# A change to a kernel

A Trainium2 kernel in raw Bass. Each change is traced through the code before it is run; then its result is given, and at the end why.

## The inputs

The reference program's inputs, by name, type and shape:

~~~text
L0_attn_inp: float32 [1, 1024, 256]
L0_attn_rms_w: float32 [256]
L0_attn_w_qkv: float32 [256, 6144]
L0_attn_k_pos: float32 [32, 64, 64]
L0_attn_v_pos: float32 [32, 64, 64]
L0_attn_kc_w: float32 [32, 64, 64, 64]
L0_attn_kc_b: float32 [32, 64]
L0_attn_vc_w: float32 [32, 64, 64, 64]
L0_attn_vc_b: float32 [32, 64]
L0_attn_mem_kv: float32 [2, 32, 4, 64]
L0_attn_w_comb: float32 [256, 96]
L0_attn_b_comb: float32 [96]
L0_attn_w_out: float32 [2048, 256]
L0_ffn_w1: float32 [1024, 256]
L0_ffn_b1: float32 [1024]
L0_ffn_w2: float32 [256, 1024]
L0_ffn_b2: float32 [256]
~~~

## The kernel

This version passes the check below. Parts that the changes do not touch are left out, as marked.

~~~python
from contextlib import ExitStack
import concourse.bass as bass
from concourse import mybir
F32 = mybir.dt.float32
F32R = mybir.dt.float32r
ALU = mybir.AluOpType
ACT = mybir.ActivationFunctionType
AX = mybir.AxisListType
P = 128
S, DIM, H, DH = 1024, 256, 32, 64
W = 128
KW = W + 64
CBS = 64
NB = S // CBS
T = S // P
KT = DIM // P
NP = H // 2
DFF = 1024
FT = DFF // P
SCALE = DH ** -0.5
NEG = -1e30
LN_EPS, RMS_EPS, Q_EPS = 1e-5, 1.1920929e-07, 1e-8
WARM, WARM_HALF, WARM_SPLIT = 23, 2, 3
ROUND = 1.5 * 2 ** 23
PRO_ITEMS = ["k0", "k1", "v0", "v1", "q0", "q1", "g0", "g1"]
FFN_ITEMS = [f"h{g}_{f}" for g in range(2) for f in range(FT)]
FFN_OUT = [f"f{g}_{j}" for g in range(2) for j in range(2)]
ORDER = PRO_ITEMS + [x for g in range(2) for x in FFN_ITEMS[g * FT:(g + 1) * FT] + FFN_OUT[g * 2:g * 2 + 2]]
RING0 = len(ORDER)
PAIR_ITEMS = ["k0", "k1", "v0", "v1", "q0", "q1", "t0", "t1", "c0", "c1", "y0", "y1", "y2", "y3"]
LAST_ITEMS = ["c0", "c1", "y0", "y1", "y2", "y3"]
RING_PER_PAIR = len(PAIR_ITEMS)
assert RING0 % 2 == 0 and all(int(x[-1]) % 2 == n % 2 for n, x in enumerate(ORDER))
def layer(nc, inp, rms_w, proj_d, pos_d, conv_d, bias_d, w_comb, b_comb, w_out, w1_d, b1, w2_d, b2, out):
    with ExitStack() as ctx:
        def sb(name, shape, dtype=F32, at=ctx):
            return at.enter_context(nc.sbuf_tensor(name, shape, dtype))
        def sem(name):
            return ctx.enter_context(nc.semaphore(name))
# ... lines 40 to 44 left out
        pos_T = sb("pos_T", [P, NP, 2, CBS])
# ... lines 46 to 60 left out
        k_T = [sb("k_T0", [P, S]), kqv1[:, 0]]
# ... lines 62 to 64 left out
        kvb = sb("kvb", [P, CBS, 64])
# ... lines 66 to 122 left out
        bank = [ctx.enter_context(nc.psum_tensor(f"bank{n}", [P, 512], F32)) for n in range(8)]
        ring, p_conv, p_sim, p_pt, p_o = bank[0:2], bank[2], bank[3:5], [bank[5], bank[7]], bank[6]
# ... lines 125 to 132 left out
        pos0_in, comb_in, comb_split = sem("pos0_in"), sem("comb_in"), sem("comb_split")
        proj_in = [sem(f"proj_in{s}") for s in range(2)]
        conv_in = [[sem(f"conv_in{s}_{m}") for m in range(4)] for s in range(2)]
        bias_in = [sem(f"bias_in{s}") for s in range(2)]
        outw_in = [sem(f"outw_in{s}") for s in range(2)]
        consts = sem("consts")
        xr_ready, xn_ready = sem("xr_ready"), sem("xn_ready")
        rt_in, rt_out = sem("rt_in"), sem("rt_out")
        dch = sem("dch")
        pch = sem("pch")
        wabs, wsum, wtot, wq_ready, wt_ready = sem("wabs"), sem("wsum"), sem("wtot"), sem("wq_ready"), sem("wt_ready")
        b2_added = sem("b2_added")
        glog, gexp, gates = sem("glog"), sem("gexp"), sem("gates")
        filled = [sem(f"ring_filled{n}") for n in range(2)]
        emptied = [sem(f"ring_emptied{n}") for n in range(2)]
        bd2_ready, bd_ready, conv_done, conv_evac = sem("bd2_ready"), sem("bd_ready"), sem("conv_done"), sem("conv_evac")
        csT_done, csT_evac = sem("csT_done"), sem("csT_evac")
        sel_done, ckcv, csim_done = sem("sel_done"), sem("ckcv"), sem("csim_done")
        csim_read, cs_ready, ce_ready, pc_ready = sem("csim_read"), sem("cs_ready"), sem("ce_ready"), sem("pc_ready")
        w_split = sem("w_split")
        xt_done, xh_ready, x_split = sem("xt_done"), sem("xh_ready"), [sem(f"x_split{n}") for n in range(2)]
        xn_h_ready, gh_ready, g_split = sem("xn_h_ready"), sem("gh_ready"), sem("g_split")
        xnt_done, xn_split = sem("xnt_done"), [sem(f"xn_split{n}") for n in range(2)]
        vt_done, vt_out = [sem(f"vt_done{n}") for n in range(2)], sem("vt_out")
        cchain, lchain = sem("cchain"), sem("lchain")
        sim_done, sim_read, exp_done = sem("sim_done"), sem("sim_read"), sem("exp_done")
        r_ready, p_ready, pt_done, pt_evac = sem("r_ready"), sem("p_ready"), sem("pt_done"), sem("pt_evac")
        pv_done, o_evac = sem("pv_done"), sem("o_evac")
        comp_done, oh_ready, ow_split = sem("comp_done"), sem("oh_ready"), sem("ow_split")
        step_begun, split_begun = sem("step_begun"), sem("split_begun")
        stored = sem("stored")
        FREE_EXP, FREE_PT, FREE_PV, FREE_BANK = 4, 4, 4, 1
        def wait_filled(eng, k):
            eng.wait_ge(filled[k % 2], k // 2 + 1)
        def pro(name):
            return ORDER.index(name)
        class Pair:
            def __init__(self, i, s):
                self.i, self.s, self.p = i, s, i * 2 + s
                self.nxt = None if s == -1 else (1 - s)
                self.nxt_use = i + s
            def ordinal(self, name, items=PAIR_ITEMS):
                return self.p * (RING_PER_PAIR // 2) + (RING0 // 2 + items.index(name) // 2 + 1)
        def ring_wait_free(pe, b, ordinal):
            pe.wait_ge(emptied[b], ordinal - 1)
        block = ctx.enter_context(nc.Block())
        @block.sync
        def _(sp):
            def load_proj(q, s):
                sp.dma_start(proj_w[s][:], proj_d[bass.ds(q, 1)].rearrange("a c k j n -> (a c) k j n")).then_inc(proj_in[s], 16)
            def load_conv(q, s):
                src = conv_d[bass.ds(q, 1)].rearrange("a c t n -> (a c) t n")
                for m in range(4):
                    sp.dma_start(conv_w[s][:, 16 * m:16 * m + 16], src[:, 16 * m:16 * m + 16]).then_inc(conv_in[s][m], 16)
            def load_bias(q, s):
                sp.dma_start(conv_b[s][0:64], bias_d[bass.ds(q, 1)].rearrange("a r n -> (a r) n")).then_inc(bias_in[s], 16)
            def load_outw(q, s):
                sp.dma_start(out_w[s][:], w_out[bass.ds(q * P, P)]).then_inc(outw_in[s], 16)
# ... lines 191 to 193 left out
            load_proj(0, 0)
            sp.dma_start(pos_T[:, 0:1], pos_d[:, 0:1]).then_inc(pos0_in, 16)
            sp.dma_start(w1_s, w1_d).then_inc(w12_in, 16)
            sp.dma_start(w2_s, w2_d).then_inc(w12_in, 16)
# ... lines 198 to 201 left out
            load_conv(0, 0)
            sp.dma_start(pos_T[:, 1:], pos_d[:, 1:]).then_inc(pos_in, 16)
            sp.wait_ge(consts, 1)
            load_bias(0, 0)
# ... lines 206 to 208 left out
            load_outw(1, 1)
            sp.wait_ge(conv_evac, 1)
            load_conv(2, 0)
            load_bias(2, 0)
            sp.wait_ge(filled[1], pro("f1_1") // 2 + 1)
            load_conv(1, 1)
            def pair(i, s):
                p = i * 2 + s
                sp.wait_ge(filled[1], p * (RING_PER_PAIR // 2) + (RING0 // 2 - 4))
                load_proj(p + 2, s)
                if p:
                    sp.wait_ge(conv_evac, p + 1)
                    load_conv(p + 2, s)
                    load_bias(p + 2, s)
                sp.wait_ge(filled[1], p * (RING_PER_PAIR // 2) + (RING0 // 2 + RING_PER_PAIR // 2))
                load_outw(p + 2, s)
# ... lines 225 to 227 left out
            for m in range(4):
                sp.wait_ge(emptied[m % 2], (NP - 1) * (RING_PER_PAIR // 2) + (RING0 // 2 + LAST_ITEMS.index(f"y{m}") // 2 + 1))
                sp.dma_start(out[0, 256 * m:256 * m + 256].rearrange("(b p) c -> p b c", p=P),
                             acc[:, 2 * m:2 * m + 2]).then_inc(stored, 16)
            sp.wait_ge(stored, 64)
        @block.gpsimd
        def _(pool):
            n = [0]
            def link(ins):
                n[0] += 1
                ins.then_inc(pch, 1)
                pool.wait_ge(pch, n[0])
# ... lines 240 to 248 left out
            def split_weights(slot, use, q):
                split_high(slot, use, 0)
                split_high(slot, use, 1)
                if q == 0:
                    pool.wait_ge(xr_ready, T)
                split_low(slot, q, 0)
                split_low(slot, q, 1)
            def split_high(slot, use, kt):
                if kt == 0:
                    pool.wait_ge(proj_in[slot], (use + 1) * 16)
                    pool.sem_inc(split_begun, 1)
                pool.tensor_copy(out=pw_h[:, kt], in_=proj_w[slot][:, kt]).then_inc(w_split, 1)
            def split_low(slot, q, kt):
                pool.wait_ge(w_split, q * 4 + (kt + 2))
                pool.tensor_tensor(out=pw_l[:, kt], in0=proj_w[slot][:, kt], in1=pw_h[:, kt], op=ALU.subtract).then_inc(w_split, 1)
                if kt == KT - 1:
                    pool.wait_ge(w_split, q * 4 + 4)
# ... lines 266 to 277 left out
            built = [0]
            def build(kv, half):
                c = slice(512 * half, 512 * half + 512)
                for h in range(2):
                    r = slice(64 * h, 64 * h + 64)
                    src = (k_T[0] if kv == 0 else v_T)[r, c].rearrange("p (n t) -> p t n", t=CBS)
                    pos = pos_T[r, 0, kv].unsqueeze(2).broadcast_to([64, CBS, NB // 2])
                    o = 32 * kv + 16 * h + NB // 2 * half
                    built[0] += 1
                    pool.tensor_tensor(out=kvb[r, :, o:o + NB // 2], in0=src, in1=pos, op=ALU.add).then_inc(bd_ready, 1)
                    pool.wait_ge(bd_ready, built[0])
            pool.wait_ge(pos0_in, 16)
            for kv, name in enumerate(("k", "v")):
                for half in range(2):
                    pool.wait_ge(emptied[half], pro(f"{name}{half}") // 2 + 1)
                    build(kv, half)
            pool.wait_ge(wq_ready, 3)
# ... lines 295 to 297 left out
            for m in range(4):
                pool.tensor_tensor(out=acc[:, 2 * m:2 * m + 2], in0=acc[:, 2 * m:2 * m + 2], in1=b2b, op=ALU.add).then_inc(b2_added, 1)
            pool.wait_ge(b2_added, 4)
            pool.wait_ge(filled[1], pro("q1") // 2 + 1)
# ... lines 302 to 323 left out
            link(pool.tensor_copy(out=cv_bd[:], in_=cv_f[:]))
            pool.tensor_copy(out=pc_T[:].rearrange("p (b n) -> p b n", b=T), in_=cv_f[:].unsqueeze(1).broadcast_to([P, T, P])).then_inc(consts, 1)
            pool.wait_ge(pos_in, 16)
            for b in range(2):
# ... lines 328 to 330 left out
            def pair(i, s, prep, split):
                pr = Pair(i, s)
                def scale(b):
                    lo = 0 if b else 64
                    pool.wait_ge(r_ready, pr.p * T + (b + 1))
                    pool.tensor_tensor(out=prob[:, b % 4, :, lo:KW], in0=prob[:, b % 4, :, lo:KW],
                                       in1=rloc[:, b].unsqueeze(2).broadcast_to([P, 2, KW - lo]), op=ALU.mult).then_inc(p_ready, 1)
                scale(0)
                scale(1)
                if pr.p == NP - 1:
                    scale(2)
                    scale(3)
                pool.wait_ge(outw_in[s], (i + 1) * 16)
                pool.wait_ge(filled[1], pr.p * (RING_PER_PAIR // 2) + RING0 // 2)
                pool.tensor_copy(out=ow_h[:], in_=out_w[s][:]).then_inc(ow_split, 1)
                pool.wait_ge(ow_split, pr.p * 2 + 1)
                pool.tensor_tensor(out=ow_l[:], in0=out_w[s][:], in1=ow_h[:], op=ALU.subtract).then_inc(ow_split, 1)
                if pr.p < NP - 1:
                    scale(2)
                    scale(3)
                scale(4)
                scale(5)
                if split:
                    pool.wait_ge(filled[1], pr.ordinal("q1"))
                    split_high(s, i + 1, 0)
                    split_high(s, i + 1, 1)
                scale(6)
                scale(7)
                if split:
                    split_low(s, pr.p + 2, 0)
                    split_low(s, pr.p + 2, 1)
            for i in range(NP // 2 - 1):
                pair(i, 0, True, True)
# ... lines 364 to 367 left out
        def _(pe):
            def item_pro(name, fn):
                k = pro(name)
                if k >= 2:
                    pe.wait_ge(emptied[k % 2], k // 2)
                fn(ring[k % 2]).then_inc(filled[k % 2], 1)
            def tr4(blocks):
                def f(ps):
                    for j, a in enumerate(blocks):
                        w = a.shape[0]
                        last = pe.transpose(ps[:, j * w:(j + 1) * w], a, ident[0:w, 0:w])
                    return last
                return f
            def project(j, half):
                def f(ps):
                    parts = [(w, x, kt) for kt in range(KT) for w, x in ((pw_h, xr_h), (pw_l, xr_h), (pw_h, xr_l))]
                    for n, (w, x, kt) in enumerate(parts):
                        last = pe.matmul(ps[:], w[:, kt, j, :], x[:, kt, half * 512:half * 512 + 512],
                                         start=(n == 0), stop=(n == len(parts) - 1))
                    return last
                return f
            def v_back(to, done):
                for j in range(T):
                    for h in range(2):
                        d = slice(64 * h, 64 * h + 64)
                        last = pe.transpose(to[h][:, 64 * j:64 * j + 64], v_T[d, j * P:(j + 1) * P], ident[d, d])
                        if j == T - 1:
                            last.then_inc(done[h], 1)
            def conv(slot, use, t0, t1):
                for t in range(t0, t1):
                    if t == t0 or t % 16 == 0:
                        pe.wait_ge(conv_in[slot][t // 16], (use + 1) * 16)
                    for kv in range(2):
                        g = 64 * (t % 2) + 32 * kv
                        last = pe.matmul(p_conv[g:g + 32, 0:64], kvb[:, t, 32 * kv:32 * kv + 32],
                                         conv_w[slot][:, t, 64 * kv:64 * kv + 64],
                                         start=(t < 2), stop=(t >= CBS - 2), skip_group_check=True,
                                         tile_position=(0, g))
                return last
            def sims(p, s, step):
                if p + step:
                    pe.wait_ge(sim_read, p * T + 2 * step)
                for b in (2 * step, 2 * step + 1):
                    for sub in range(2):
                        q = b * P + 64 * sub
                        for h in range(2):
                            r = slice(64 * h, 64 * h + 64)
                            keys = k_T[s][r, q - W:q + 64] if b else k_T[s][r, 0:P]
                            if b + sub == 0:
                                keys = k_T[s][r, 0:64].unsqueeze(1).broadcast_to([64, 2, 64])
                            to = p_sim[h][64 * sub:64 * sub + 64, (b % 2) * 256 + (0 if b else 64):(b % 2) * 256 + KW]
                            if b + sub == 0:
                                to = to.rearrange("p (a n) -> p a n", a=2)
                            last = pe.matmul(to, q_T[s][r, q:q + 64], keys, start=True, stop=True, skip_group_check=True)
                    last.then_inc(sim_done, 1)
            pe.wait_ge(consts, 2)
            def warm(n):
                for _ in range(n):
                    pe.matmul(p_pt[1][:, 0:P], ident[:], ident[:], start=True, stop=True)
# ... lines 427 to 442 left out
            for b in range(2):
                pe.wait_ge(emptied[b], pro(f"v{b}") // 2 + 1)
            v_back(p_sim, vt_done)
            pe.wait_ge(comb_split, 2)
            def gate_logits(g):
                def f(ps):
                    for j in range(4):
                        parts = [(x, w, kt) for kt in range(KT) for x, w in ((xr_h, wc_h), (xr_h, wc_l), (xr_l, wc_h))]
                        for n, (x, w, kt) in enumerate(parts):
                            last = pe.matmul(ps[:, j * 96:(j + 1) * 96], x[:, kt, (4 * g + j) * P:(4 * g + j + 1) * P], w[:, kt],
                                             start=(n == 0), stop=(n == len(parts) - 1))
                    return last
                return f
# ... lines 456 to 465 left out
                    def f(ps, g=g, ft=ft):
                        for kt in range(KT):
                            for x in (xn_h, xn_l):
                                last = pe.matmul(ps[:], w1_T[:, kt, ft * P:(ft + 1) * P], x[:, kt, g * 512:g * 512 + 512],
                                                 start=(kt == 0 and x is xn_h), stop=(kt == KT - 1 and x is xn_l))
                        return last
# ... lines 472 to 488 left out
                    def f(ps, g=g, j=j):
                        for m in range(2):
                            for ft in range(FT):
                                if g == j == m == 0 and ft % 4 == 0:
                                    pe.wait_ge(wt_ready, 3 + ft // 4)
                                if j == m == 0:
                                    pe.wait_ge(g_split, FT * g + ft + 1)
                                for x in (g_h, g_l):
                                    last = pe.matmul(ps[:, m * DIM:(m + 1) * DIM], x[:, ft, (2 * j + m) * P:(2 * j + m + 1) * P],
                                                     w2_T[:, ft], start=(ft == 0 and x is g_h), stop=(ft == FT - 1 and x is g_l))
                        return last
                    item_pro(f"f{g}_{j}", f)
            def pair(i, s, prep):
# ... lines 502 to 505 left out
                def item(name, fn):
                    b = int(name[1]) % 2
                    ring_wait_free(pe, b, pr.ordinal(name, PAIR_ITEMS if prep else LAST_ITEMS))
                    fn(ring[b]).then_inc(filled[b], 1)
                def turn_probs(step, p=p):
                    pe.wait_ge(pt_evac, p * T + (2 * step + FREE_BANK))
                    for b in (2 * step, 2 * step + 1):
                        pe.wait_ge(p_ready, p * T + (b + 1))
                        for h in range(2):
                            for c in range(0 if b else 1, 2):
                                for sub in range(2):
                                    q = slice(64 * sub, 64 * sub + 64)
                                    n = 256 * c + 128 * (b % 2) + 64 * h
                                    f = ((b % 4) * 2 + h) * 256 + 64 * (1 - sub) + W * c
                                    last = pe.transpose(p_pt[sub][:, n:n + 64], prob_pad[q, f:f + P], ident[q, q])
                        last.then_inc(pt_done, 1)
# ... lines 522 to 535 left out
                def comp_turn():
                    pe.wait_ge(pc_ready, p + 1)
                    for b in range(2):
                        ring_wait_free(pe, b, pr.ordinal(f"c{b}", PAIR_ITEMS if prep else LAST_ITEMS))
                    for j in range(T):
                        for sub in range(2):
                            q = slice(64 * sub, 64 * sub + 64)
                            last = pe.transpose(ring[sub][0:96, 64 * j:64 * j + 64],
                                                c_p[q, j].rearrange("p a n -> p (a n)").bitcast(F32), ident[q, q])
                            if j == T - 1:
                                last.then_inc(filled[sub], 1)
                def comp_out(half):
                    if half == 0:
                        for b in range(2):
                            pe.wait_ge(emptied[b], pr.ordinal(f"c{b}", PAIR_ITEMS if prep else LAST_ITEMS))
                    elif prep:
                        pe.wait_ge(o_evac, p * 2 + (1 + FREE_BANK))
                    pe.matmul(o_bank[half][:].rearrange("p (b s n) -> p b s n", b=4, s=2), cv_bd[:],
                              pc_T[:].rearrange("p (s b n) -> p b s n", s=2, b=T)[:, 4 * half:4 * half + 4],
                              start=(half == 1 and prep), stop=(half == 0 or not prep), skip_group_check=True).then_inc(comp_done, 1)
                def y(j):
                    half = j // 2
                    def f(ps):
                        for m in range(2):
                            c = (2 * (j % 2) + m) * P
                            for n, (x, w) in enumerate(((o_h, ow_h), (o_h, ow_l), (o_l, ow_h))):
                                last = pe.matmul(ps[:, m * DIM:(m + 1) * DIM], x[:, half, c:c + P], w[:], start=(n == 0), stop=(n == 2))
                        return last
                    pe.wait_ge(o_evac, p * 2 + (half + 1 + FREE_BANK))
                    pe.wait_ge(ow_split, p * 2 + 2)
                    item(f"y{j}", f)
                def select(p):
                    pe.wait_ge(conv_evac, p + 1)
                    for h in range(2):
                        pe.matmul(ck_ps[64 * h:64 * h + 64, 16 * h:16 * h + 16], conv_s[:], sel[:, 16 * h:16 * h + 16],
                                  start=True, stop=True, skip_group_check=True)
                    pe.matmul(cv_ps, sel_v[:].rearrange("p a b -> p (a b)"), conv_s[:], start=True, stop=True,
                              skip_group_check=True).then_inc(sel_done, 1)
# ... lines 574 to 602 left out
                for g in range(4):
                    last = pe.matmul(cst_ps[32 * g:32 * g + 32], ck_bd[:], q_T[s][:, g * 256:(g + 1) * 256],
                                     start=True, stop=True, skip_group_check=True)
                last.then_inc(csT_done, 1)
                sims(p, s, 1)
                pe.wait_ge(csT_evac, p + 1)
                for j in range(2):
                    last = pe.transpose(p_conv[:, 256 + j * P:256 + (j + 1) * P], cs_T[:, j * P:(j + 1) * P], ident[:])
                last.then_inc(csim_done, 1)
                item("v0", project(2, 0))
                item("v1", project(2, 1))
                turn_probs(0)
                sims(p, s, 2)
                item("q0", project(0, 0))
                item("q1", project(0, 1))
                pe.wait_ge(bd2_ready, p * 8 + 8)
                pe.wait_ge(csim_read, p + 1)
                conv(nx, pr.nxt_use, 0, 16)
                for half in range(2):
                    pe.wait_ge(emptied[half], pr.ordinal(f"v{half}"))
                    ring_wait_free(pe, half, pr.ordinal(f"t{half}"))
                v_back(ring, filled)
                turn_probs(1)
                sims(p, s, 3)
                pv(0)
                pv(1)
                comp_turn()
                turn_probs(2)
                sims(p + 1, nx, 0)
                comp_out(0)
                conv(nx, pr.nxt_use, 16, 40)
# ... lines 634 to 639 left out
                if ahead:
                    conv(nx, pr.nxt_use, 40, CBS).then_inc(conv_done, 1)
                pv(2)
                pv(3)
# ... lines 644 to 647 left out
                else:
                    conv(nx, pr.nxt_use, 40, CBS).then_inc(conv_done, 1)
                y(2)
                y(3)
# ... lines 652 to 658 left out
        def _(act):
            def item_pro(name):
                k = pro(name)
                assert k % 2 == 0
                act.wait_ge(filled[0], k // 2 + 1)
                return ring[0]
            def take(name, slot, ps):
                if name == "k0":
                    return act.copy(k_T[slot][:, 0:512], ps[:])
                if name == "v0":
                    return act.copy(v_T[:, 0:512], ps[:])
                if name == "q0":
                    return act.mul(q_T[slot][:, 0:512], ps[:], SCALE)
                if name == "t0":
                    return act.copy(v_tok[slot][:, :, 0:64], ps[:].rearrange("p (b n) -> p b n", b=T))
                return act.copy(pc_T[0:96, 0:512], ps[0:96, :])
            def load_table(func):
                act.activation(unused[:, 0:1], unused[:, 1:2], func)
# ... lines 677 to 690 left out
            def abs_sums(n, w_s, halves=(0, 1)):
                act.wait_ge(w12_in, 32)
                for half in halves:
                    part = w_s[:, half:half + 1] if n == 0 else w_s[:, 4 * half:4 * half + 4]
                    if n + half:
                        act.wait_ge(wabs, 2 * n + half)
                    act.activation(w_abs.rearrange("p (a b) -> p a b", a=part.shape[1]), part, ACT.Abs,
                                   accum_out=wstat[:, 4 + 2 * n + half:5 + 2 * n + half]).then_inc(wabs, 1)
            abs_sums(0, w1_s, (0,))
            take("k0", 0, item_pro("k0")).then_inc(emptied[0], 1)
            abs_sums(0, w1_s, (1,))
            take("v0", 0, item_pro("v0")).then_inc(emptied[0], 1)
            abs_sums(1, w2_s)
            take("q0", 0, item_pro("q0")).then_inc(emptied[0], 1)
            def layer_normed(b):
                act.activation(xc[:, b], xr[:, b], ACT.Copy, scale=stat[:, 5, b:b + 1]).then_inc(xn_ready, 1)
# ... lines 707 to 712 left out
            ps = item_pro("g0")
            act.copy(sig[:, 0:4].rearrange("p b n -> p (b n)"), ps[:, 0:384]).then_inc(emptied[0], 1)
            for half in range(2):
                for kt in range(KT):
# ... lines 717 to 719 left out
            def cast(n, w_T, w_s):
                act.wait_ge(wq_ready, n + 1)
                act.activation(w_T, w_s, ACT.Copy, bias=-ROUND).then_inc(wt_ready, 1)
            def cast_w1(n):
                cast(n, w1_T[:, :, 512 * n:512 * n + 512], w1_s[:, :, 512 * n:512 * n + 512])
            def cast_w2(half):
                cast(2, w2_T[:, 4 * half:4 * half + 4], w2_s[:, 4 * half:4 * half + 4])
            cast_w1(0)
            act.wait_ge(small_in, 48)
            for g in range(2):
                for ft in range(FT):
# ... lines 731 to 733 left out
                    if n == 2:
                        act.wait_ge(bd_ready, 8)
                    if n >= 4:
                        act.wait_ge(g_split, n - 3)
                    act.activation(g_f[ft % 4], ring[k % 2][:], ACT.Gelu, bias=b1_c[:, ft:ft + 1]).then_inc(emptied[k % 2], 1)
                    if ft % 2 == 0:
                        act.wait_ge(emptied[0], k // 2 + 1)
                        act.copy(g_h[:, ft], g_f[ft % 4]).then_inc(gh_ready, 1)
                    if n == 1:
# ... lines 743 to 754 left out
            def exps(p, b):
                lo = 0 if b else 64
                act.wait_ge(sim_read, p * T + (b + 1))
                act.wait_ge(pt_done, p * T + (b + 1))
                for h in range(2):
                    act.activation(prob[:, b % 4, h, lo:KW], s_neg[:, b % 2, h, lo:KW], ACT.Exp, bias=ncol[:, b, h:h + 1],
                                   scale=-1.0, accum_out=lsum[:, b, h:h + 1]).then_inc(exp_done, 1)
            def pair(i, s, prep):
                pr = Pair(i, s)
                p = pr.p
                def evac(name):
                    act.wait_ge(filled[0], pr.ordinal(name, PAIR_ITEMS if prep else LAST_ITEMS))
                    take(name, s if name == "c0" else pr.nxt, ring[0]).then_inc(emptied[0], 1)
                def turned(step, p=p):
                    act.wait_ge(pt_done, p * T + (2 * step + 2 + FREE_PT))
                    act.wait_ge(pv_done, p * T + (2 * step - 2 + FREE_PV))
                    lo = 0 if step else 128
                    for sub in range(1 if step == 3 or (step == 2 and prep) else 2):
                        act.copy(turned_pt[step % 2][:, sub, lo:], p_pt[sub][:, lo:]).then_inc(pt_evac, 1)
                o_bank = [p_o, p_o if prep else p_conv]
                def o_high(half):
                    act.wait_ge(comp_done, p * 2 + half + 1)
                    act.wait_ge(pv_done, p * T + (4 * half + 4 + FREE_PV))
                    act.copy(o_h[:, half], o_bank[half][:]).then_inc(oh_ready, 1)
                def built(n):
                    act.wait_ge(bd2_ready, p * 8 + 2 * n)
                def second_half(name):
                    act.wait_ge(filled[1], pr.ordinal(name))
                    if name == "k1":
                        built(2)
                        last = act.copy(k_T[pr.nxt][:, 512:1024], ring[1][:])
                    elif name == "v1":
                        built(4)
                        last = act.copy(v_T[:, 512:1024], ring[1][:])
                    else:
                        last = act.mul(q_T[pr.nxt][:, 512:1024], ring[1][:], SCALE)
                    last.then_inc(emptied[1], 1)
                if not prep:
                    exps(p, 4)
                    exps(p, 5)
                    turned(1)
                    act.wait_ge(csT_done, p + 1)
                    act.copy(cs_T[:], cst_ps).then_inc(csT_evac, 1)
                    exps(p, 6)
                    exps(p, 7)
                    act.wait_ge(cs_ready, p + 1)
                    act.activation(c_e[:], c_s[:], ACT.Exp).then_inc(ce_ready, 1)
                    turned(2)
                    turned(3)
                    evac("c0")
                    o_high(0)
                    o_high(1)
                    return
                built(1)
                evac("k0")
                act.wait_ge(csT_done, p + 1)
                act.copy(cs_T[:], cst_ps).then_inc(csT_evac, 1)
                second_half("k1")
                exps(p, 2)
                exps(p, 3)
                built(3)
                evac("v0")
                turned(0)
                second_half("v1")
                act.wait_ge(cs_ready, p + 1)
                act.activation(c_e[:], c_s[:], ACT.Exp).then_inc(ce_ready, 1)
                evac("q0")
                exps(p, 4)
                second_half("q1")
                exps(p, 5)
                evac("t0")
                turned(1)
                exps(p, 6)
                exps(p, 7)
                evac("c0")
                turned(2)
# ... lines 831 to 849 left out
        def _(dve):
            n = [0]
            def link(ins):
                n[0] += 1
                ins.then_inc(dch, 1)
                dve.wait_ge(dch, n[0])
            def item_pro(name):
                k = pro(name)
                dve.wait_ge(filled[k % 2], k // 2 + 1)
                return ring[k % 2]
            def bn_stats(b0, b1):
                for b in range(b0, b1):
                    if b % 2 == 0:
                        dve.wait_ge(x_in[b // 2], 16)
                    last = dve.bn_stats(out=bn[:, b], in_=acc[:, b])
                return last
            def col(n, h):
                return stat[:, n, 4 * h:4 * h + 4]
            def var_eps(h):
                for b in range(4 * h, 4 * h + 4):
                    last = dve.bn_aggr(out=mv[:, b], in_=bn[:, b])
                link(last)
                dve.tensor_scalar(col(2, h), mv[:, 4 * h:4 * h + 4, 1], LN_EPS, None, ALU.add).then_inc(rt_in, 1)
            def mean_square(h):
                dve.wait_ge(rt_out, 2 * h + 1)
                link(dve.reciprocal(col(6, h), col(4, h)))
                link(dve.tensor_tensor(out=col(0, h), in0=col(6, h), in1=col(6, h), op=ALU.mult))
                link(dve.tensor_tensor(out=col(1, h), in0=col(0, h), in1=mv[:, 4 * h:4 * h + 4, 1], op=ALU.mult))
                dve.tensor_scalar(col(3, h), col(1, h), RMS_EPS, None, ALU.add).then_inc(rt_in, 1)
            def both_scales(h):
                dve.wait_ge(rt_out, 2 * h + 2)
                link(dve.reciprocal(col(7, h), col(5, h)))
                link(dve.tensor_tensor(out=col(0, h), in0=col(7, h), in1=col(6, h), op=ALU.mult))
            def normed(b):
                dve.tensor_scalar(xr[:, b], acc[:, b], mv[:, b, 0:1], stat[:, 0, b:b + 1], ALU.subtract, ALU.mult).then_inc(xr_ready, 1)
# ... lines 885 to 899 left out
            def take(name, slot, ps):
                if name == "k1":
                    return dve.tensor_copy(k_T[slot][:, 512:1024], ps[:])
                if name == "v1":
                    return dve.tensor_copy(v_T[:, 512:1024], ps[:])
                if name == "q1":
                    return dve.tensor_scalar(q_T[slot][:, 512:1024], ps[:], SCALE, None, ALU.mult)
                if name == "t1":
                    return dve.tensor_copy(v_tok[slot][:, :, 64:128], ps[:].rearrange("p (b n) -> p b n", b=T))
                return dve.tensor_copy(pc_T[0:96, 512:1024], ps[0:96, :])
            def build(q, kv, half, ps):
                for h in range(2):
                    r = slice(64 * h, 64 * h + 64)
                    pos = pos_T[r, q, kv].unsqueeze(2).broadcast_to([64, CBS, NB // 2])
                    c = 32 * kv + 16 * h + NB // 2 * half
                    dve.tensor_tensor(out=kvb[r, :, c:c + NB // 2], in0=ps[r, :].rearrange("p (n t) -> p t n", t=CBS),
                                      in1=pos, op=ALU.add).then_inc(bd2_ready, 1)
            dve.wait_ge(rms_in, 16)
            for half in range(2):
                for kt in range(KT):
                    n_q = 2 * half + kt
                    c = slice(512 * half, 512 * half + 512)
                    dve.wait_ge(xh_ready, n_q + 1)
                    dve.scalar_tensor_tensor(out=xr_l[:, kt, c], in0=xq[n_q][:], scalar=rms_c[:, kt:kt + 1], in1=xr_h[:, kt, c],
                                             op0=ALU.mult, op1=ALU.subtract).then_inc(x_split[half], 1)
            def prep0(name):
                ps = item_pro(name)
                take(name, 0, ps).then_inc(emptied[1], 1)
            prep0("k1")
            prep0("v1")
            dve.wait_ge(wabs, 4)
            for j in range(2):
                dve.tensor_tensor(out=wstat[:, j:j + 1], in0=wstat[:, 4 + 2 * j:5 + 2 * j], in1=wstat[:, 5 + 2 * j:6 + 2 * j],
                                  op=ALU.add).then_inc(wsum, 1)
            prep0("q1")
            dve.wait_ge(vt_done[1], 1)
# ... lines 936 to 939 left out
            def ternary(n_w, w_s):
                link(dve.tensor_scalar(w_s, w_s, wstat[:, 8 + n_w:9 + n_w], 1.0, ALU.mult, ALU.min))
                dve.tensor_scalar(w_s, w_s, -1.0, ROUND, ALU.max, ALU.add).then_inc(wq_ready, 1)
            ternary(0, w1_s[:, :, 0:512])
            for half in range(2):
# ... lines 945 to 951 left out
            ps = item_pro("g1")
            dve.tensor_copy(sig[:, 4:8].rearrange("p b n -> p (b n)"), ps[:, 0:384]).then_inc(emptied[1], 1)
            ternary(1, w2_s)
            dve.wait_ge(small_in, 48)
            def conv_out(q, slot, use):
                dve.wait_ge(conv_done, q + 1)
                dve.wait_ge(bias_in[slot], (use + 1) * 16)
                dve.tensor_tensor(out=conv_s[:], in0=p_conv[:, 0:64], in1=conv_b[slot][:], op=ALU.add).then_inc(conv_evac, 1)
            def scores(p, b):
                lo = 0 if b else 64
                dve.wait_ge(sim_done, p * T + (b // 2 * 2 + 2))
                dve.wait_ge(exp_done, (p * T + b) * 2 + 2)
                dve.sem_inc(step_begun, 1)
                for h in range(2):
                    ins = dve.tensor_tensor_reduce(
                        out=s_neg[:, b % 2, h, lo:KW], in0=p_sim[h][:, (b % 2) * 256 + lo:(b % 2) * 256 + KW],
                        in1=mask_l[:, 1 if b else 0, lo:], scale=-1.0, scalar=-NEG * 2, op0=ALU.add, op1=ALU.min,
                        accum_out=ncol[:, b, h:h + 1])
                ins.then_inc(sim_read, 1)
            for g in range(2):
                for ft in range(FT):
                    n_h = FT * g + ft
                    dve.wait_ge(emptied[ft % 2], pro(f"h{g}_{ft}") // 2 + 1)
                    if ft % 2:
                        link(dve.tensor_copy(g_h[:, ft], g_f[ft % 4]))
# ... lines 977 to 979 left out
                    if n_h == 3:
                        for b in range(2):
                            dve.wait_ge(emptied[b], pro(f"g{b}") // 2 + 1)
                        dve.tensor_tensor(out=sig[:], in0=sig[:], in1=bc_r[:].unsqueeze(1).broadcast_to([P, T, 3 * H]),
                                          op=ALU.add).then_inc(glog, 1)
                if g == 0:
                    dve.wait_ge(gexp, 2)
# ... lines 987 to 994 left out
                for j in range(2):
                    ps = item_pro(f"f{g}_{j}")
                    a = acc[:, 4 * g + 2 * j:4 * g + 2 * j + 2].rearrange("p b c -> p (b c)")
                    dve.tensor_tensor(out=a, in0=a, in1=ps[:], op=ALU.add).then_inc(emptied[pro(f"f{g}_{j}") % 2], 1)
                if g == 0:
                    link(dve.reciprocal(sig[:, 4:8], sig[:, 4:8]))
                    sg = sig[:].rearrange("p b (q h k) -> p q b h k", h=2, k=3)
                    dve.tensor_tensor(out=gate[:, :, 0], in0=sg[:, :, :, :, 0], in1=sg[:, :, :, :, 1], op=ALU.add).then_inc(gates, 1)
                    dve.tensor_copy(gate[:, :, 1], sg[:, :, :, :, 2]).then_inc(gates, 1)
            dve.wait_ge(gates, 2)
            CCHAIN = 8
            scaled = [0]
            def pair(i, s, prep):
                pr = Pair(i, s)
                p = pr.p
                c = [0]
                def link_c(ins):
                    c[0] += 1
                    ins.then_inc(cchain, 1)
                    dve.wait_ge(cchain, p * CCHAIN + c[0])
                def build_from(name):
                    b = int(name[1])
                    dve.wait_ge(filled[b], pr.ordinal(name))
                    build(p + 1, int(name[0] == "v"), b, ring[b])
                def evac(name):
                    dve.wait_ge(filled[1], pr.ordinal(name, PAIR_ITEMS if prep else LAST_ITEMS))
                    take(name, s if name == "c1" else pr.nxt, ring[1]).then_inc(emptied[1], 1)
                o_bank = [p_o, p_o if prep else p_conv]
                def row_scale(b, n=1, p=p):
                    scaled[0] += 1
                    dve.wait_ge(exp_done, (p * T + b + n - 1) * 2 + (2 + FREE_EXP))
                    dve.reciprocal(rinv[:, b:b + n], lsum[:, b:b + n]).then_inc(lchain, 1)
                    dve.wait_ge(lchain, scaled[0])
                    dve.tensor_tensor(out=rloc[:, b:b + n], in0=rinv[:, b:b + n], in1=gate[:, p, 0, b:b + n],
                                      op=ALU.mult).then_inc(r_ready, n)
                def y_add(j, pr=pr, items=PAIR_ITEMS if prep else LAST_ITEMS):
                    dve.wait_ge(filled[j % 2], pr.ordinal(f"y{j}", items))
                    a = acc[:, 2 * j:2 * j + 2].rearrange("p b c -> p (b c)")
                    dve.tensor_tensor(out=a, in0=a, in1=ring[j % 2][:], op=ALU.add).then_inc(emptied[j % 2], 1)
                def o_low(half):
                    dve.wait_ge(oh_ready, p * 2 + half + 1)
                    dve.tensor_tensor(out=o_l[:, half], in0=o_bank[half][:], in1=o_h[:, half], op=ALU.subtract).then_inc(o_evac, 1)
                def turned_back(step):
                    dve.wait_ge(pt_done, p * T + (2 * step + 2 + FREE_PT))
                    dve.wait_ge(pv_done, p * T + (2 * step - 2 + FREE_PV))
                    dve.tensor_copy(turned_pt[step % 2][:, 1], p_pt[1][:]).then_inc(pt_evac, 1)
                if not prep:
# ... lines 1042 to 1054 left out
                    dve.wait_ge(csim_done, p + 1)
                    dve.tensor_tensor(out=c_s[:], in0=csim_ps, in1=mask_c[:].unsqueeze(2).broadcast_to([P, T, 2, NB]), op=ALU.add).then_inc(csim_read, 1)
                    dve.wait_ge(csim_read, p + 1)
                    cs2 = c_s[:].rearrange("p b h n -> p (b h) n")
                    link_c(dve.tensor_reduce(c_m[:], cs2, AX.X, ALU.max))
                    dve.tensor_tensor(out=cs2, in0=cs2, in1=c_m[:].unsqueeze(2).broadcast_to([P, 2 * T, NB]), op=ALU.subtract).then_inc(cs_ready, 1)
                    row_scale(6, 2)
                    y_add(3, Pair(i, 0), PAIR_ITEMS)
# ... lines 1063 to 1071 left out
                    turned_back(3)
                    evac("c1")
                    o_low(0)
                    o_low(1)
                    for j in range(4):
                        y_add(j)
                    return
                dve.wait_ge(sel_done, p + 1)
                for h in range(2):
                    dve.tensor_copy(ck_bd[64 * h:64 * h + 64, 16 * h:16 * h + 16], ck_ps[64 * h:64 * h + 64, 16 * h:16 * h + 16])
                link_c(dve.tensor_tensor(out=cv_f[0:96].rearrange("p (h o) -> p h o", h=2), in0=cv_ps.unsqueeze(1).broadcast_to([96, 2, DH]),
                                         in1=block_m[0:96], op=ALU.mult))
                link_c(dve.tensor_copy(cv_bd[0:96], cv_f[0:96]))
                dve.tensor_tensor(out=cv_bd[64:96], in0=cv_f[64:96], in1=cv_bd[64:96], op=ALU.subtract).then_inc(ckcv, 1)
                row_scale(0, 2)
                build_from("k0")
                build_from("k1")
                scores(p, 2)
                scores(p, 3)
                dve.wait_ge(csim_done, p + 1)
                dve.tensor_tensor(out=c_s[:], in0=csim_ps, in1=mask_c[:].unsqueeze(2).broadcast_to([P, T, 2, NB]), op=ALU.add).then_inc(csim_read, 1)
                build_from("v0")
                build_from("v1")
                dve.wait_ge(csim_read, p + 1)
                cs2 = c_s[:].rearrange("p b h n -> p (b h) n")
                link_c(dve.tensor_reduce(c_m[:], cs2, AX.X, ALU.max))
                dve.tensor_tensor(out=cs2, in0=cs2, in1=c_m[:].unsqueeze(2).broadcast_to([P, 2 * T, NB]), op=ALU.subtract).then_inc(cs_ready, 1)
                row_scale(2, 2)
                scores(p, 4)
                scores(p, 5)
                dve.wait_ge(ce_ready, p + 1)
                ce2 = c_e[:].rearrange("p b h n -> p (b h) n")
# ... lines 1104 to 1143 left out
_INS = ["x", "rms", "proj", "pos", "conv", "bias", "L0_attn_w_comb", "L0_attn_b_comb",
# ... lines 1145 to 1149 left out
    pos = _np.stack([a["L0_attn_k_pos"], a["L0_attn_v_pos"]])
# ... lines 1151 to 1163 left out
def kernel(**inputs):
# ... lines 1165 to 1170 left out
    data = laid_out(inputs)
    for name in _INS:
        a = _np.ascontiguousarray(data[name])
        arrays[f"in_{name}_dram"] = a
        args.append(nc.dram_tensor(f"in_{name}_dram", a.shape, _mybir.dt.from_np(a.dtype), kind="ExternalInput").ap())
    args.append(nc.dram_tensor("out_0_dram", (1, S, DIM), F32, kind="ExternalOutput").ap())
# ... lines 1177 to 1180 left out
~~~

## The check

Each version is built for the chip and then run in the instruction-level simulator with its race detector on. The run must end, and the outputs must be finite and agree with the reference within bounds. A version can fail by a data race, a semaphore race, a deadlock, NaN or inf, wrong values, a read of memory that it has not written, or a refusal by the build. The simulator fills memory that was never written with NaN and refuses most reads of bytes that still belong to an earlier tile.

## Change 1, to the kernel above

~~~diff
--- before.py
+++ after.py
@@ -145,7 +145,7 @@
         glog, gexp, gates = sem("glog"), sem("gexp"), sem("gates")
         filled = [sem(f"ring_filled{n}") for n in range(2)]
         emptied = [sem(f"ring_emptied{n}") for n in range(2)]
-        bd2_ready, bd_ready, conv_done, conv_evac = sem("bd2_ready"), sem("bd_ready"), sem("conv_done"), sem("conv_evac")
+        kb_ready, vb_ready, bd_ready, conv_done, conv_evac = sem("kb_ready"), sem("vb_ready"), sem("bd_ready"), sem("conv_done"), sem("conv_evac")
         csT_done, csT_evac = sem("csT_done"), sem("csT_evac")
         sel_done, ckcv, csim_done = sem("sel_done"), sem("ckcv"), sem("csim_done")
         csim_read, cs_ready, ce_ready, pc_ready = sem("csim_read"), sem("cs_ready"), sem("ce_ready"), sem("pc_ready")
@@ -345,6 +345,17 @@
                 pool.tensor_copy(out=ow_h[:], in_=out_w[s][:]).then_inc(ow_split, 1)
                 pool.wait_ge(ow_split, pr.p * 2 + 1)
                 pool.tensor_tensor(out=ow_l[:], in0=out_w[s][:], in1=ow_h[:], op=ALU.subtract).then_inc(ow_split, 1)
+                if prep:
+                    pool.wait_ge(ow_split, pr.p * 2 + 2)
+                    for half in range(2):
+                        pool.wait_ge(emptied[half], pr.ordinal(f"k{half}"))
+                        for h in range(2):
+                            r = slice(64 * h, 64 * h + 64)
+                            src = k_T[pr.nxt][r, 512 * half:512 * half + 512].rearrange("p (n t) -> p t n", t=CBS)
+                            pos = pos_T[r, pr.p + 1, 0].unsqueeze(2).broadcast_to([64, CBS, NB // 2])
+                            o = 16 * h + NB // 2 * half
+                            pool.tensor_tensor(out=kvb[r, :, o:o + NB // 2], in0=src, in1=pos, op=ALU.add).then_inc(kb_ready, 1)
+                            pool.wait_ge(kb_ready, pr.p * 4 + 2 * half + h + 1)
                 if pr.p < NP - 1:
                     scale(2)
                     scale(3)
@@ -615,7 +626,8 @@
                 sims(p, s, 2)
                 item("q0", project(0, 0))
                 item("q1", project(0, 1))
-                pe.wait_ge(bd2_ready, p * 8 + 8)
+                pe.wait_ge(kb_ready, p * 4 + 4)
+                pe.wait_ge(vb_ready, p * 4 + 4)
                 pe.wait_ge(csim_read, p + 1)
                 conv(nx, pr.nxt_use, 0, 16)
                 for half in range(2):
@@ -777,14 +789,13 @@
                     act.wait_ge(pv_done, p * T + (4 * half + 4 + FREE_PV))
                     act.copy(o_h[:, half], o_bank[half][:]).then_inc(oh_ready, 1)
                 def built(n):
-                    act.wait_ge(bd2_ready, p * 8 + 2 * n)
+                    act.wait_ge(vb_ready, p * 4 + 2 * n)
                 def second_half(name):
                     act.wait_ge(filled[1], pr.ordinal(name))
                     if name == "k1":
-                        built(2)
                         last = act.copy(k_T[pr.nxt][:, 512:1024], ring[1][:])
                     elif name == "v1":
-                        built(4)
+                        built(2)
                         last = act.copy(v_T[:, 512:1024], ring[1][:])
                     else:
                         last = act.mul(q_T[pr.nxt][:, 512:1024], ring[1][:], SCALE)
@@ -805,14 +816,13 @@
                     o_high(0)
                     o_high(1)
                     return
-                built(1)
                 evac("k0")
                 act.wait_ge(csT_done, p + 1)
                 act.copy(cs_T[:], cst_ps).then_inc(csT_evac, 1)
                 second_half("k1")
                 exps(p, 2)
                 exps(p, 3)
-                built(3)
+                built(1)
                 evac("v0")
                 turned(0)
                 second_half("v1")
@@ -913,7 +923,7 @@
                     pos = pos_T[r, q, kv].unsqueeze(2).broadcast_to([64, CBS, NB // 2])
                     c = 32 * kv + 16 * h + NB // 2 * half
                     dve.tensor_tensor(out=kvb[r, :, c:c + NB // 2], in0=ps[r, :].rearrange("p (n t) -> p t n", t=CBS),
-                                      in1=pos, op=ALU.add).then_inc(bd2_ready, 1)
+                                      in1=pos, op=ALU.add).then_inc(vb_ready, 1)
             dve.wait_ge(rms_in, 16)
             for half in range(2):
                 for kt in range(KT):
@@ -1015,7 +1025,7 @@
                 def build_from(name):
                     b = int(name[1])
                     dve.wait_ge(filled[b], pr.ordinal(name))
-                    build(p + 1, int(name[0] == "v"), b, ring[b])
+                    build(p + 1, 1, b, ring[b])
                 def evac(name):
                     dve.wait_ge(filled[1], pr.ordinal(name, PAIR_ITEMS if prep else LAST_ITEMS))
                     take(name, s if name == "c1" else pr.nxt, ring[1]).then_inc(emptied[1], 1)
@@ -1084,8 +1094,6 @@
                 link_c(dve.tensor_copy(cv_bd[0:96], cv_f[0:96]))
                 dve.tensor_tensor(out=cv_bd[64:96], in0=cv_f[64:96], in1=cv_bd[64:96], op=ALU.subtract).then_inc(ckcv, 1)
                 row_scale(0, 2)
-                build_from("k0")
-                build_from("k1")
                 scores(p, 2)
                 scores(p, 3)
                 dve.wait_ge(csim_done, p + 1)
~~~

### Trace

1. Hunks, in order.
- Semaphores: `bd2_ready` is replaced by `kb_ready` and `vb_ready`.
- Pool `pair`: under `prep`, four adds read `k_T[pr.nxt]` and `pos_T[r, pr.p + 1, 0]`, write K columns 0:32 of `kvb`, and increment `kb_ready`.
- PE: the wait before `conv(nx, pr.nxt_use, 0, 16)` becomes `kb_ready` p*4+4 and `vb_ready` p*4+4.
- ACT: `built(n)` waits for `vb_ready` p*4+2n. The two K waits go, and the V ones become `built(1)` and `built(2)`.
- DVE: `build` increments `vb_ready`, `build_from` fixes kv=1, and the k0 and k1 builds go.

2. Counts. At p=0 Pool increments `kb_ready` to 1,2 (half 0) and 3,4 (half 1), and its own waits are 2*half+h+1 = 1,2,3,4. At p=7 they run 29..32, and PE waits 32. At p=14 they run 57..60, and PE waits 60. The V side gives two increments per `build_from`, so v0 brings p*4+2 and v1 brings p*4+4. `built(1)` and `built(2)` ask for exactly these. Each semaphore has one incrementing engine. The counts agree.

3. Who writes `k_T[nxt]` before Pool reads it? ACT does: `take("k0", pr.nxt, ring[0]).then_inc(emptied[0], 1)`, and for k1 `act.copy(k_T[pr.nxt][:, 512:1024], ring[1][:])` followed by `last.then_inc(emptied[1], 1)`. Pool waits `emptied[half] >= pr.ordinal(f"k{half}")`, which is p*7+RING0//2+1 on both rings. RING0 is 8+2*(8+2)=28, so p=0 gives 15, p=7 gives 64 and p=14 gives 113. Could another item's increment meet 15? `ring_wait_free` holds each item until the previous one on its ring is emptied, so increment 15 is k0's or k1's own. The increment rides on the copy and is a completion signal.

4. Contents. k0 and k1 are plain copies without SCALE, so Pool adds the same fp32 numbers DVE formerly took from PSUM. Column `o = 16*h + 8*half` covers 0..7, 8..15, 16..23 and 24..31, the old layout with kv=0. The source view is [64, 64, 8], and so are the broadcast pos and the output. pos index p+1 reaches 15 at p=14, inside NP=16. Pool ran `pool.wait_ge(pos_in, 16)` before its pairs, so those bytes have landed.

5. Operand legality. Pool touches `k_T`, `pos_T` and `kvb`, all SBUF. The Trainium skill's PSUM page forbids GpSimd any PSUM access, and the new source is the evacuated copy, not `ring`. The prologue `build` on Pool has the same shapes, and its in0, in1 and out share partitions r.

6. Is the old `kvb` still being read when Pool overwrites K columns? The conv for pair p ends in `.then_inc(conv_done, 1)` on PE. DVE's `conv_out` waits on it and raises `conv_evac`, and `select(p)` waits `conv_evac` p+1. The k0/k1 items lie in PE lines left out (574 to 602). Even if they preceded `select`, they follow y3 of pair p-1 on the ring, and y(2), y(3) are issued after conv 40..64. The Trainium skill's TensorE page says matmuls complete in program order, so `filled` for k0 follows every conv read. ACT's `emptied` follows `filled`, and Pool follows that. Ordered.

7. Pool and DVE may now write `kvb` at the same time. Do bytes meet? DVE writes c = 32 + 16*h + 8*half, columns 32..63, and Pool writes 0..31. They are disjoint within every 64-column row. ACT and DVE likewise interleave halves of `v_tok` with `[:, :, 0:64]` and `[:, :, 64:128]`. DVE's own WAR against conv is kept by `dve.wait_ge(sel_done, p + 1)` ahead of its V builds.

8. RAW into conv: PE waits for both full counts before t=0, and conv 16..40 and 40..64 come later in the same queue. The V wait still places DVE past its `ck_ps`/`cv_ps` reads, and `csim_read` remains for the p_conv bank.

9. Removed ACT waits. They kept ACT's ring read behind DVE's K build; DVE no longer reads the ring for K. Did they also guard the `k_T[nxt]` write? From p=2 on, earlier readers of that slot are `sims(p-1, ...)` on PE, issued before k0, and Pool's read in pair p-2. The latter is closed because PE passed `kb_ready` for p-2 before `filled` for k0 of pair p. For p=0, `k_T[1]` is `kqv1[:, 0]`, whose storage is left out. k0 needs f1_0 emptied and PE has finished f1_1's matmuls, so the prologue readers on PE are done. DVE's remaining prologue work there is the f1_1 add on `acc` and a ring bank. Any alias is not visible, so nothing is charged to it.

10. For v0 and v1, ACT and DVE both read the ring bank. The Trainium skill's PSUM page says two engines reading one bank and quadrant collide. ACT's `built(1)` precedes `evac("v0")` and `built(2)` precedes the v1 copy, so the DVE reads finish first.

11. Can Pool's new position deadlock? Pool stops at `emptied` for k0/k1 before scale(2). ACT reaches `second_half("k1")` after csT_done and cs_T. PE's printed waits towards that point need DVE's ckcv and sim_read. The first printed use of `p_ready` in pair p is `turn_probs(0)`, needing p*8+2, which scale(0) and scale(1) have already given. The weights for pair p's projections were split in Pool's pair p-1. PE next needs `kb_ready` before conv 0..16, and only afterwards `turn_probs(1)`, which needs scale(2) and scale(3). DVE's `row_scale(2, 2)` hangs on exp_done, not on Pool's K build. No cycle appears.

12. Pool neighbours. `ow_l` is followed by `pool.wait_ge(ow_split, pr.p * 2 + 2)`, the exact count, and each add is followed by a wait on its own increment. The Q7 cores are thus kept together. `scale(2)` touches prob and rloc only. Its delay harms no buffer reuse, since `exps` for the later block in that prob slot waits on `pt_done`, which follows `p_ready`.

13. `prep` in Pool's `pair` was unused in the printed body. The calls for (i,1) and the final pairs are left out. The printed one passes True at s=0.

14. Later PE reads of the new key slot, `sims(p + 1, nx, 0)`, follow `pe.wait_ge(emptied[half], pr.ordinal(f"v{half}"))`, which covers both K copies.

15. Weighing. No fault was found. The riskiest new access is Pool's read of `k_T[pr.nxt]` with its write of `kvb` columns 0:32; `pool.wait_ge(emptied[half], pr.ordinal(f"k{half}"))` closes the read and, through `filled`, the overwrite. The residue lies in the left-out calls and the `kqv1` storage. The version is expected to pass.

Verdict before the run: it passes the check (chance of passing: 88 in 100).

### Result

The version passed the check. It also gave the right result on a Trainium2 chip.

## Why change 1 passed

A near version failed with a data race:

~~~text
RaceCondition: Serialization hazard (Pool instruction with Q7 core 4 reading SBUF partitions 64-79 then Pool instruction with Q7 core 0 reading SBUF partitions 64-79): the earlier instruction is Pool instruction #61 and engine Pool is only synchronized with Pool instructions through #60 when the current instruction issues; two Q7 cores both reading, or both writing, the same 16 SBUF partitions at the same time can corrupt data and hang the Pool engine (seen on trn2 hardware). Make the Pool engine wait for the earlier instruction's completion before it issues the current one.
Earlier instruction:
[cut]
~~~

From that version to this one:

~~~diff
--- before.py
+++ after.py
@@ -347,4 +347,5 @@
                 pool.tensor_tensor(out=ow_l[:], in0=out_w[s][:], in1=ow_h[:], op=ALU.subtract).then_inc(ow_split, 1)
                 if prep:
+                    pool.wait_ge(ow_split, pr.p * 2 + 2)
                     for half in range(2):
                         pool.wait_ge(emptied[half], pr.ordinal(f"k{half}"))
@@ -355,4 +356,5 @@
                             o = 16 * h + NB // 2 * half
                             pool.tensor_tensor(out=kvb[r, :, o:o + NB // 2], in0=src, in1=pos, op=ALU.add).then_inc(kb_ready, 1)
+                            pool.wait_ge(kb_ready, pr.p * 4 + 2 * half + h + 1)
                 if pr.p < NP - 1:
                     scale(2)
~~~

The riskiest point is Pool itself, where start-64 adds are placed between full-width Pool instructions. A Pool instruction's Q7 cores are counted from its operand's start partition. `ow_l` starts at 0, so its core 4 reads partitions 64-79. The h=1 add reads `k_T[pr.nxt][r, ...]` from partition 64, so its core 0 reads the same 16.

The message reports this as core 4 then core 0, with Pool synchronized only through #60. Core 4 comes first, so the earlier instruction is the full-width one. The `ow_l` subtract is the only full-width one that the near version left without a wait before the adds, so it is #61, and #60 is the `ow_h` copy, already waited for by `pool.wait_ge(ow_split, pr.p * 2 + 1)`. The added `pool.wait_ge(ow_split, pr.p * 2 + 2)` orders that subtract before the adds.

`pool.wait_ge(kb_ready, pr.p * 4 + 2 * half + h + 1)` closes the opposite case: the last h=1 add (core 0 on 64-79) before full-width `scale(2)` (core 4 on 64-79). No run isolates that pair. The old prologue `build` has the same start-64 adds and waits on `bd_ready` after each.

The deciding rule comes from the message. The GPSIMD skill page adds that consecutive Pool instructions are no barrier between cores. The cross-engine order holds too: `emptied[half]` at the k ordinal (15, 64, 113 for p=0, 7, 14) follows ACT's copy to `k_T`.

The trace in hindsight. The forecast was right. Step 12 decided it by naming both waits on Pool and saying that the Q7 cores are "kept together", but it never worked out that core 4 and core 0 meet on partitions 64-79, nor the last add against `scale(2)`.

Step 11 is false where it says "PE's printed waits towards that point need DVE's ckcv": no printed PE line waits on `ckcv`. Step 15 names the `k_T[pr.nxt]` read with the `kvb` write as the riskiest access, and `emptied` as what closes it; the near version had that same wait and still failed, on Pool's own order.

Steps 6, 9, 11 and 13 lean partly on left-out lines: the place of the k items, the storage of `kqv1`, the PE waits before them, and the remaining calls. The pass settles for the simulator the deadlock doubt of step 11 and the alias doubt of step 9; the right result on the chip agrees.

To carry over. When work on a half-partition slice starting at 64 moves to Pool among full-width instructions, map each Q7 core from its operand's start partition. Then check that Pool waits for completion both before the first such instruction and after the last.
